# A change to a kernel

A Trainium2 kernel in Tile. Each change is traced through the code before it is run; then its result is given, and at the end why.

## The inputs

The reference program's inputs, by name, type and shape:

~~~text
x: float32 [625, 768]
src: int32 [20625]
dst: int32 [20625]
L0_gnn_W: float32 [768, 768]
L0_gnn_b: float32 [768]
L0_ffn_norm1_w: float32 [768]
L0_ffn_norm3_w: float32 [768]
L0_ffn_gate_w: float32 [8, 768]
L0_ffn_w1: float32 [8, 1024, 768]
L0_ffn_b1: float32 [8, 1024]
L0_ffn_w2: float32 [8, 768, 1024]
L0_ffn_b2: float32 [8, 768]
L0_ffn_w3: float32 [8, 1024, 768]
L0_ffn_b3: float32 [8, 1024]
L0_ffn_fc1_w: float32 [2048, 768]
L0_ffn_fc1_b: float32 [2048]
L0_ffn_fc2_w: float32 [768, 2048]
L0_ffn_fc2_b: float32 [768]
L1_gnn_W_fc: float32 [64, 64]
L1_gnn_attn_l: float32 [12, 64]
L1_gnn_attn_r: float32 [12, 64]
L1_gnn_W_res: float32 [64, 64]
L1_ffn_norm_w: float32 [768]
L1_ffn_router_w: float32 [8, 768]
L1_ffn_gate_w: float32 [8, 1536, 768]
L1_ffn_up_w: float32 [8, 1536, 768]
L1_ffn_down_w: float32 [8, 768, 1536]
~~~

## The kernel

This version passes the check below. Parts that the changes do not touch are left out, as marked.

~~~python
import numpy as np
import concourse.bass as bass
import concourse.tile as tile
from concourse import mybir
from concourse.bass import ds
from concourse.masks import make_identity
F32 = mybir.dt.float32
F16 = mybir.dt.float16
BF16 = mybir.dt.bfloat16
I32 = mybir.dt.int32
U32 = mybir.dt.uint32
AF = mybir.ActivationFunctionType
OP = mybir.AluOpType
AX = mybir.AxisListType
PSUM = bass.MemoryType.PSUM
ENG = mybir.EngineType
P = 128
N = 625
T = 5
NT = T * P
D = 768
C6 = D // P
HF = D // 2
H = 12
DH = 64
NE = 8
EDGES = 20625
ECH = 162
SLACK = 8
WS = 256.0
IWS = 1.0 / WS
RT8 = 8.0 ** 0.5
CAPS = [256, 192, 176, 160, 152, 152, 136, 128]
SLOTS = sum(CAPS)
BASES = [sum(CAPS[:r]) for r in range(NE)]
OVF0 = 4096.0
ROWS = NT + P
def blocks_of(caps):
    out = []
    for r, cap in enumerate(caps):
        out.append([(o, min(P, cap - o)) for o in range(0, cap, P)])
    return out
class Kern:
    def __init__(self, tc, A, caps=None, slack=SLACK):
        self.tc, self.nc, self.A = tc, tc.nc, A
        self.caps = list(caps or CAPS)
        self.bases = [sum(self.caps[:r]) for r in range(NE)]
        self.slots = sum(self.caps)
        self.blocks = blocks_of(self.caps)
        self.block_ids, n = [], 0
        for b in self.blocks:
            self.block_ids.append(list(range(n, n + len(b))))
            n += len(b)
        self.nb = n
        self.slack = slack
    def bcast(self, ap, shape, axis):
        for a in sorted(axis if isinstance(axis, (list, tuple)) else [axis]):
            ap = ap.unsqueeze(a)
        return ap.to_broadcast(shape)
    def rsqrt(self, pool, v, n):
        nc = self.nc
        sh = pool.tile([P, n], I32, name="rq_i")
        nc.vector.tensor_scalar(sh, v.bitcast(I32), 1, None, op0=OP.logical_shift_right)
        y = pool.tile([P, n], I32, name="rq_y")
        nc.vector.tensor_scalar(y, sh, -1.0, float(0x5F3759DF), op0=OP.mult, op1=OP.add)
        cur = y.bitcast(F32)
        for _ in range(4):
            a = pool.tile([P, n], F32, name="rq_a")
            nc.vector.tensor_tensor(a, cur, cur, op=OP.mult)
            b = pool.tile([P, n], F32, name="rq_b")
            nc.vector.scalar_tensor_tensor(b, a, -0.5, v, op0=OP.mult, op1=OP.mult)
            nxt = pool.tile([P, n], F32, name="rq_c")
            nc.vector.scalar_tensor_tensor(nxt, b, 1.5, cur, op0=OP.add, op1=OP.mult)
            cur = nxt
        return cur
    def stats(self, pool, x, mv):
        nc = self.nc
        st = pool.tile([P, 2, 6], F32, name="bn")
        for i in range(2):
            nc.vector.bn_stats(st[:, i, :], x[:, i * HF:(i + 1) * HF])
        nc.vector.bn_aggr(mv, st)
    def split_w(self, st, h, l):
        nc = self.nc
        nc.scalar.activation(h, st, AF.Copy, scale=WS)
        nc.vector.scalar_tensor_tensor(l, st, WS, h, op0=OP.mult, op1=OP.subtract)
    def to_T(self, ps, tag, x, t, th, tl):
        nc = self.nc
        for g in range(2):
            pt = ps.tile([P, 512], F32, name=tag)
            for c in range(3):
                k = 3 * g + c
                nc.tensor.transpose(pt[:, c * P:(c + 1) * P], x[:, k * P:(k + 1) * P], self.idf)
            v = pt[:, :3 * P].rearrange("p (c n) -> p c n", c=3)
            hh = th[:, 3 * g:3 * g + 3, t * P:(t + 1) * P]
            nc.scalar.activation(hh, v, AF.Copy)
            nc.vector.tensor_tensor(tl[:, 3 * g:3 * g + 3, t * P:(t + 1) * P], v, hh, op=OP.subtract)
    def row(self, name, i):
        a = self.A["rows"]
        t = self.rows.tile([P, D], F32, name="row")
        self.nc.sync.dma_start(t, a[i:i + 1, :].to_broadcast([P, D]))
        return t
    def consts(self, pool):
        nc = self.nc
        self.idf = pool.tile([P, P], F32, name="idf")
        make_identity(nc, self.idf)
        self.idh = pool.tile([P, P], F16, name="idh")
        nc.vector.tensor_copy(self.idh, self.idf)
        w = self.slots + P
        self.iota = pool.tile([P, w], F16, name="iota")
        nc.gpsimd.iota(self.iota, pattern=[[1, w]], base=0, channel_multiplier=0,
                       allow_small_or_imprecise_dtypes=True)
        self.pidx = pool.tile([P, 1], F32, name="pidx")
        nc.gpsimd.iota(self.pidx, pattern=[[0, 1]], base=0, channel_multiplier=1,
                       allow_small_or_imprecise_dtypes=True)
        self.iof = pool.tile([P, P], F32, name="iof")
        nc.gpsimd.iota(self.iof, pattern=[[1, P]], base=0, channel_multiplier=0,
                       allow_small_or_imprecise_dtypes=True)
        self.ones_h = pool.tile([P, P], F16, name="ones_h")
        nc.vector.memset(self.ones_h, 1.0)
        self.ones_f = pool.tile([P, P], F32, name="ones_f")
        nc.vector.memset(self.ones_f, 1.0)
        self.tri = pool.tile([P, P], F16, name="tri")
        nc.vector.tensor_scalar(self.tri, self.iof, self.pidx, None, op0=OP.is_gt)
        self.last = pool.tile([P, 1], F32, name="last")
        nc.vector.tensor_scalar(self.last, self.pidx, float(N - (T - 1) * P), None, op0=OP.is_lt)
        self.dummy = pool.tile([P, 1], F32, name="dummy")
        nc.vector.tensor_scalar(self.dummy, self.pidx, float(NT), None, op0=OP.add)
        self.ndummy = pool.tile([P, 1], F32, name="ndummy")
        nc.vector.tensor_scalar(self.ndummy, self.dummy, -1.0, None, op0=OP.mult)
        self.lt8 = pool.tile([P, NE, NE], F32, name="lt8")
        for e in range(NE):
            nc.vector.tensor_scalar(self.lt8[:, e, :], self.iof[:, :NE], float(e), None, op0=OP.is_lt)
        self.capt = pool.tile([P, 2, NE], F32, name="capt")
# ... lines 134 to 136 left out
        self.step = pool.tile([P, T], F32, name="step")
        for j in range(T):
            nc.vector.memset(self.step[:, j:j + 1], float(P * j))
    def gnn0(self):
        tc, nc, A = self.tc, self.nc, self.A
        X = self.X
        with tc.tile_pool(name="g0", bufs=1) as g0, \
                tc.tile_pool(name="g0s", bufs=2) as sm, \
                tc.tile_pool(name="g0p", bufs=2, space=PSUM) as ps:
            C = g0.tile([P, T, NT], F32, name="C")
            e_i = g0.tile([P, 2, ECH], I32, name="e_i")
# ... lines 148 to 150 left out
            e_f = g0.tile([P, 2, ECH], F32, name="e_f")
            nc.vector.tensor_copy(e_f, e_i)
            wst = []
            for j in range(3):
                w = self.wst.tile([P, 2 * D], F32, name="wst")
# ... lines 156 to 158 left out
            mv = g0.tile([P, T, 2], F32, name="mv")
            for t in range(T):
                self.stats(sm, X[:, t, :], mv[:, t, :])
            ve = g0.tile([P, T], F32, name="ve")
            nc.vector.tensor_scalar(ve, mv[:, :, 1], 1e-5, None, op0=OP.add)
            r0 = self.rsqrt(sm, ve, T)
            xTh = g0.tile([P, C6, NT], F16, name="xTh")
            xTl = g0.tile([P, C6, NT], F16, name="xTl")
            for t in range(T):
                xl = sm.tile([P, D], F32, name="xl")
# ... lines 169 to 171 left out
            Wh = g0.tile([P, C6, D], F16, name="Wh")
            Wl = g0.tile([P, C6, D], F16, name="Wl")
# ... lines 174 to 176 left out
            hf = g0.tile([P, T, D], F32, name="hf")
            for t in range(T):
                for g in range(2):
                    ph = ps.tile([P, 512], F32, name="tp")
# ... lines 181 to 188 left out
            deg = g0.tile([P, T], F32, name="deg")
# ... lines 190 to 198 left out
            for k in range(ECH):
                os_ = sm.tile([P, NT], F16, name="os", bufs=4)
                nc.vector.tensor_scalar(os_, self.iota[:, :NT], e_f[:, 0, k:k + 1], None, op0=OP.is_equal)
                for t in range(spans[k][0], spans[k][1] + 1):
                    od = sm.tile([P, P], F16, name="od", bufs=4)
                    nc.vector.tensor_scalar(od, self.iota[:, t * P:(t + 1) * P], e_f[:, 1, k:k + 1], None,
                                            op0=OP.is_equal)
                    if k == first[t]:
                        pc[t] = ps.tile([P, 2, 512], F32, name="pc")
# ... lines 208 to 213 left out
            dsum = g0.tile([P, 1], F32, name="dsum")
            nc.vector.tensor_reduce(dsum, deg, axis=AX.X, op=OP.add)
            pt = ps.tile([P, 512], F32, name="tp")
            nc.tensor.matmul(pt[:, :1], self.ones_f, dsum, start=True, stop=True)
            miss = g0.tile([P, 1], F32, name="miss")
            nc.vector.tensor_scalar(miss, pt[:, :1], float(EDGES), float(ECH), op0=OP.not_equal, op1=OP.mult)
            miss_i = g0.tile([P, 1], I32, name="miss_i")
# ... lines 221 to 223 left out
            with tc.If(todo > 0):
                nc.vector.memset(C, 0.0)
                nc.vector.memset(deg, 0.0)
                with tc.For_i(0, todo, 1) as k:
                    os_ = sm.tile([P, NT], F16, name="os", bufs=4)
                    nc.vector.tensor_scalar(os_, self.iota[:, :NT], e_f[:, 0, ds(k, 1)], None, op0=OP.is_equal)
                    for t in range(T):
                        od = sm.tile([P, P], F16, name="od", bufs=4)
                        nc.vector.tensor_scalar(od, self.iota[:, t * P:(t + 1) * P], e_f[:, 1, ds(k, 1)], None,
                                                op0=OP.is_equal)
                        pcg = ps.tile([P, 2, 512], F32, name="pc")
# ... lines 235 to 242 left out
            CTh = g0.tile([P, T, NT], F16, name="CTh")
            CTl = g0.tile([P, T, NT], F16, name="CTl")
            for s in range(T):
                for g in range(2):
                    nn = 3 if g == 0 else 2
                    pt = ps.tile([P, 512], F32, name="tp")
# ... lines 249 to 254 left out
            dg1 = g0.tile([P, T], F32, name="dg1")
            nc.vector.tensor_scalar(dg1, deg, 1.0, None, op0=OP.add)
            dinv = self.rsqrt(sm, dg1, T)
            gh = g0.tile([P, T, D], F16, name="gh")
            gl = g0.tile([P, T, D], F16, name="gl")
# ... lines 260 to 264 left out
            for t in range(T):
                po = ps.tile([P, 2, 512], F32, name="pc")
# ... lines 267 to 271 left out
                for i, (lhs, rhs, s) in enumerate(todo_mm):
                    for g in range(2):
                        nc.tensor.matmul(po[:, g, :HF], lhs, rhs[:, s, g * HF:(g + 1) * HF],
                                         start=i == 0, stop=i == len(todo_mm) - 1)
                xv = X[:, t, :].rearrange("p (g n) -> p g n", g=2)
                nc.vector.scalar_tensor_tensor(xv, po[:, :, :HF], dinv[:, t:t + 1], xv,
                                               op0=OP.mult, op1=OP.add)
    def attention(self, xfT):
        tc, nc, A = self.tc, self.nc, self.A
        X = self.X
        xTh, xTl = xfT
        w1n = self.row("norm1", 1)
        w3n = self.row("norm3", 2)
        with tc.tile_pool(name="at", bufs=1) as at, \
                tc.tile_pool(name="ats", bufs=2) as sm, \
                tc.tile_pool(name="atp", bufs=2, space=PSUM) as ps:
            mv = at.tile([P, T, 2], F32, name="mv")
            for t in range(T):
                self.stats(sm, X[:, t, :], mv[:, t, :])
            ve = at.tile([P, T], F32, name="ve")
            nc.vector.tensor_scalar(ve, mv[:, :, 1], 1e-5, None, op0=OP.add)
            r1 = self.rsqrt(sm, ve, T)
            v2 = at.tile([P, T], F32, name="v2")
            nc.vector.tensor_tensor(v2, r1, r1, op=OP.mult)
            nc.vector.tensor_tensor(v2, v2, mv[:, :, 1], op=OP.mult)
            nc.vector.tensor_scalar(v2, v2, 1e-5, None, op0=OP.add)
            r2 = self.rsqrt(sm, v2, T)
            r2s = at.tile([P, T], F32, name="r2s")
            nc.vector.tensor_scalar(r2s, r2, 1.0 / RT8, None, op0=OP.mult)
            XL = at.tile([P, T, D], F32, name="XL")
            nat = at.tile([P, T, H, 3 * DH], F16, name="nat")
            KA = at.tile([P, H, NT], F16, name="KA")
            KB = at.tile([P, H, NT], F16, name="KB")
            for t in range(T):
                nc.vector.tensor_scalar(XL[:, t, :], X[:, t, :], mv[:, t, 0:1], r1[:, t:t + 1],
                                        op0=OP.subtract, op1=OP.mult)
                xn = sm.tile([P, D], F32, name="xn")
                nc.vector.scalar_tensor_tensor(xn, XL[:, t, :], r2s[:, t:t + 1], w1n, op0=OP.mult, op1=OP.mult)
                xv = xn.rearrange("p (h d) -> p h d", h=H)
                nc.scalar.activation(nat[:, t, :, :DH], xv, AF.Copy)
                nc.vector.tensor_tensor(nat[:, t, :, DH:2 * DH], xv, nat[:, t, :, :DH], op=OP.subtract)
                nc.gpsimd.tensor_copy(nat[:, t, :, 2 * DH:], nat[:, t, :, :DH])
                for o, K in ((0, KA), (DH, KB)):
                    for g in range(3):
                        pt = ps.tile([P, 4, 2 * P], F16, name="pt")
                        for j in range(4):
                            nc.tensor.transpose(pt[:, j, :P], nat[:, t, 4 * g + j, o:o + P], self.idh)
                        dst = K[:, 4 * g:4 * g + 4, t * P:(t + 1) * P]
                        if o == 0:
                            nc.scalar.activation(dst, pt[:, :, :P], AF.Copy)
                        else:
                            nc.vector.tensor_copy(dst, pt[:, :, :P])
            ssq = at.tile([P, T], F32, name="ssq")
            for t in range(T):
                tb = slice(t * P, (t + 1) * P)
                acc = ps.tile([P, H, DH], F32, name="acc", bufs=1)
                den = sm.tile([P, H], F32, name="den")
                for h in range(H):
                    s = ps.tile([P, 1024], F32, name="s")
                    for a, b in ((0, 512), (512, N)):
                        nc.tensor.matmul(s[:, a:b], KA[:, h, tb], KA[:, h, a:b], start=True, stop=False)
                        nc.tensor.matmul(s[:, a:b], KB[:, h, tb], KA[:, h, a:b], start=False, stop=True)
                    nm = sm.tile([P, 1], F32, name="nm", bufs=4)
                    nc.vector.tensor_reduce(nm, s[:, :N], axis=AX.X, op=OP.max, negate=True)
                    pr = sm.tile([P, N], F32, name="pr", bufs=3)
                    nc.scalar.activation(pr, s[:, :N], AF.Exp, bias=nm, accum_out=den[:, h:h + 1])
                    PTh = sm.tile([P, T, P], F16, name="PTh", bufs=3)
                    PTl = sm.tile([P, T, P], F16, name="PTl", bufs=3)
                    for g in range(2):
                        ks = (0, 1, 2) if g == 0 else (3, 4)
                        pt = ps.tile([P, 4, P], F32, name="pt")
                        for j, k in enumerate(ks):
                            n = min(P, N - k * P)
                            nc.tensor.transpose(pt[:n, j, :], pr[:, k * P:k * P + n], self.idf)
                        for lo, m, n in ((0, 3, P),) if g == 0 else ((3, 1, P), (4, 1, N - 4 * P)):
                            src = pt[:n, lo - 3 * g:lo - 3 * g + m, :]
                            nc.scalar.activation(PTh[:n, lo:lo + m, :], src, AF.Copy)
                            nc.vector.tensor_tensor(PTl[:n, lo:lo + m, :], src, PTh[:n, lo:lo + m, :],
                                                    op=OP.subtract)
                    for k in range(T):
                        n = min(P, N - k * P)
                        vh, vl = nat[:n, k, h, :DH], nat[:n, k, h, DH:2 * DH]
                        o = acc[:, h, :]
                        nc.tensor.matmul(o, PTh[:n, k, :], vh, start=k == 0, stop=False)
                        nc.tensor.matmul(o, PTh[:n, k, :], vl, start=False, stop=False)
                        nc.tensor.matmul(o, PTl[:n, k, :], vh, start=False, stop=k == T - 1)
                rd = sm.tile([P, H], F32, name="rd")
                nc.vector.reciprocal(rd, den)
                nc.vector.tensor_scalar(rd, rd, RT8, None, op0=OP.mult)
                for h in range(H):
                    hs = slice(h * DH, (h + 1) * DH)
                    nc.vector.scalar_tensor_tensor(XL[:, t, hs], acc[:, h, :], rd[:, h:h + 1], XL[:, t, hs],
                                                   op0=OP.mult, op1=OP.add)
                nc.gpsimd.tensor_tensor(X[:, t, :], X[:, t, :], XL[:, t, :], op=OP.add)
                junk = sm.tile([P, D], F32, name="junk")
                nc.scalar.activation(junk, XL[:, t, :], AF.Square, accum_out=ssq[:, t:t + 1])
                self.normed(sm, ps, "pt", XL[:, t, :], ssq[:, t:t + 1], 1e-5, w3n, t, xTh, xTl)
    def normed(self, sm, ps, tag, x, ssq, eps, wrow, t, xTh, xTl):
        nc = self.nc
        ms = sm.tile([P, 1], F32, name="ms")
        nc.vector.tensor_scalar(ms, ssq, 1.0 / D, eps, op0=OP.mult, op1=OP.add)
        r = self.rsqrt(sm, ms, 1)
        xf = sm.tile([P, D], F32, name="xf")
        nc.vector.scalar_tensor_tensor(xf, x, r[:, 0:1], wrow, op0=OP.mult, op1=OP.mult)
        nc.gpsimd.dma_start(self.xf_d[t * P:(t + 1) * P, :], xf)
        self.to_T(ps, tag, xf, t, xTh, xTl)
    def route(self, key, sm, xfT, ps):
        tc, nc, A = self.tc, self.nc, self.A
        xTh, xTl = xfT
        R = {}
        big = self.rt
        def tl(shape, dt=F32, name="x"):
            return big.tile(shape, dt, name="rt_" + name)
        gst = tl([P, C6, NE], F32, "gst")
        nc.sync.dma_start(gst, A["gate_" + key])
        gw = tl([P, C6, 2, NE], F16, "gw")
        nc.scalar.activation(gw[:, :, 0, :], gst, AF.Copy, scale=WS)
        nc.vector.scalar_tensor_tensor(gw[:, :, 1, :], gst, WS, gw[:, :, 0, :], op0=OP.mult, op1=OP.subtract)
        lg = tl([P, T, NE], F32, "lg")
        pl = ps.tile([P, T, 2, NE], F32, name="xt")
# ... lines 392 to 399 left out
        nc.vector.tensor_reduce(mx, lg, axis=AX.X, op=OP.max)
# ... lines 401 to 404 left out
        nc.vector.tensor_reduce(sm_, pe, axis=AX.X, op=OP.add)
# ... lines 406 to 426 left out
        pp = ps.tile([P, T + 1, NE], F32, name="xt")
# ... lines 428 to 440 left out
        nc.vector.tensor_reduce(rank, cube, axis=AX.X, op=OP.add)
# ... lines 442 to 452 left out
        nc.vector.tensor_reduce(order, cube2, axis=AX.X, op=OP.add)
# ... lines 454 to 463 left out
        nc.vector.tensor_reduce(nblk, steps, axis=AX.X, op=OP.add)
        nc.vector.tensor_tensor(cube, self.lt8, self.bcast(nblk, [P, NE, NE], 1), op=OP.mult)
        ovb = tl([P, NE], F32, "ovb")
        nc.vector.tensor_reduce(ovb, cube, axis=AX.X, op=OP.add)
        ovt = tl([P, 1], F32, "ovt")
        nc.vector.tensor_reduce(ovt, nblk, axis=AX.X, op=OP.add)
# ... lines 470 to 473 left out
        nc.vector.tensor_scalar(diff, ovb, float(P), OVF0, op0=OP.mult, op1=OP.add)
        nc.vector.tensor_tensor(diff, diff, capE, op=OP.subtract)
        nc.vector.tensor_tensor(diff, diff, baseE, op=OP.subtract)
        slot = tl([P, T, NE], F32, "slot")
# ... lines 478 to 481 left out
        nc.vector.tensor_tensor(slot, slot, ge, op=OP.add)
# ... lines 483 to 505 left out
        pi = ps.tile([P, self.nb, 6], F32, name="xt")
        for i, (k, t) in enumerate([(k, t) for k in range(2) for t in range(T)]):
            selb = big.tile([P, self.slots + P], BF16, name="rt_selb", bufs=1)
# ... lines 509 to 533 left out
    def x_of(self, R, suf, blocks, ids, cap):
        nc, ps = self.nc, self.eps
        xh = self.xp.tile([P, C6, max(self.caps)], F16, name="xh")
        xl = self.xp.tile([P, C6, max(self.caps)], F16, name="xl")
        for (o, n), b in zip(blocks, ids):
            xg = self.xp.tile([P, D], F32, name="xg")
# ... lines 540 to 542 left out
            for g in range(2):
                pt = ps.tile([P, 3, P], F32, name="xt")
# ... lines 545 to 551 left out
    def weights(self, src, n):
        st = self.wst.tile([P, 2 * D], F32, name="wst")
        h = self.whl.tile([P, 2 * D], F16, name="wh")
        l = self.whl.tile([P, 2 * D], F16, name="wl")
        self.nc.sync.dma_start(st[:, :n], src)
        self.split_w(st[:, :n], h[:, :n], l[:, :n])
        return h, l
    def stage1(self, key, e, x, cap):
        nc, A, ps = self.nc, self.A, self.eps
        xh, xl = x
        w13, nf = A["w13_" + key], {"0": 8, "1": 12}[key]
        bt = None
        if key == "0":
            bt = self.ex.tile([P, 22], F32, name="bt")
            nc.sync.dma_start(bt, A["bias_0"][ds(e, 1)].rearrange("o p n -> (o p) n"))
            nc.vector.tensor_scalar(bt[:, 8:16], bt[:, 8:16], WS, None, op0=OP.mult)
        hh = self.ex.tile([P, 12, max(self.caps)], F16, name="hh")
        hl = self.ex.tile([P, 12, max(self.caps)], F16, name="hl")
        for f in range(nf):
            wh, wl = self.weights(w13[ds(e, 1), f].rearrange("o p n -> (o p) n"), 2 * D)
            pa = ps.tile([P, 2, 256], F32, name="ag")
# ... lines 573 to 579 left out
            si = self.ex.tile([P, max(self.caps)], F32, name="si", bufs=3)
            hp = self.ex.tile([P, max(self.caps)], F32, name="hp", bufs=3)
# ... lines 582 to 592 left out
    def stage2(self, key, e, h, cap):
        nc, A, ps = self.nc, self.A, self.eps
        hh, hl, bt = h
        nf = {"0": 8, "1": 12}[key]
        yT = self.ex.tile([P, C6, max(self.caps)], F32, name="yT")
        for d in range(C6):
            wh, wl = self.weights(A["w2_" + key][ds(e, 1), d].rearrange("o p n -> (o p) n"), nf * P)
            py = ps.tile([P, 2, 256], F32, name="ag")
# ... lines 601 to 612 left out
    def put_y(self, R, suf, yT, blocks, ids):
        nc, ps = self.nc, self.eps
        for (o, n), b in zip(blocks, ids):
            pt = ps.tile([P, 8, P], F32, name="big")
            for c in range(C6):
                nc.tensor.transpose(pt[:n, c, :], yT[:, c, o:o + n], self.idf)
            yr = self.ex.tile([P, D], F32, name="yr", bufs=3)
            nc.scalar.activation(yr[:n, :], pt[:n, :C6, :].rearrange("p c n -> p (c n)"), AF.Copy,
                                 scale=R["ws" + suf][:n, b:b + 1])
            nc.gpsimd.indirect_dma_start(
                out=self.acc_d, out_offset=bass.IndirectOffsetOnAxis(ap=R["si" + suf][:n, b:b + 1], axis=0),
                in_=yr[:n, :], in_offset=None, compute_op=OP.add)
    def experts(self, key, R, acc_d):
        tc, nc, A = self.tc, self.nc, self.A
        self.acc_d = acc_d
        regs = [nc.values_load(R["order_i"][0:1, r:r + 1], engines=[ENG.SP], min_val=0, max_val=NE - 1,
                               skip_runtime_bounds_check_because="ranks are a permutation of the experts")
                for r in range(NE)]
        x = self.x_of(R, "", self.blocks[0], self.block_ids[0], self.caps[0])
        for r in range(NE):
            h = self.stage1(key, regs[r], x, self.caps[r])
            if r + 1 < NE:
                x = self.x_of(R, "", self.blocks[r + 1], self.block_ids[r + 1], self.caps[r + 1])
            yT = self.stage2(key, regs[r], h, self.caps[r])
            self.put_y(R, "", yT, self.blocks[r], self.block_ids[r])
        big = self.rt
        def tl(shape, dt=F32, name="x"):
            return big.tile(shape, dt, name="rt_" + name)
        ctr = tl([P, 1], F32, "ctr")
        nc.vector.memset(ctr, 0.0)
        n_ov = nc.values_load(R["ovt_i"][0:1, 0:1], min_val=0, max_val=24,
                              skip_runtime_bounds_check_because="a count of blocks of tokens")
        with tc.For_i(0, n_ov, 1) as _:
            a = tl([P, NE], F32, "oa")
            nc.vector.tensor_tensor(a, ctr.to_broadcast([P, NE]), R["ovb"], op=OP.is_ge)
            b = tl([P, NE], F32, "ob")
            nc.vector.tensor_tensor(b, R["ovb"], R["nblk"], op=OP.add)
            nc.vector.tensor_tensor(b, ctr.to_broadcast([P, NE]), b, op=OP.is_lt)
            nc.vector.tensor_tensor(a, a, b, op=OP.mult)
            nc.vector.tensor_tensor(a, a, self.iof[:, :NE], op=OP.mult)
            e_f = tl([P, 1], F32, "oe")
            nc.vector.tensor_reduce(e_f, a, axis=AX.X, op=OP.add)
            e_i = tl([P, 1], I32, "oei")
            nc.vector.tensor_copy(e_i, e_f)
            e = nc.values_load(e_i[0:1, 0:1], engines=[ENG.SP], min_val=0, max_val=NE - 1,
                               skip_runtime_bounds_check_because="an expert's number")
            off = tl([P, 1], F32, "oo")
            nc.vector.tensor_scalar(off, ctr, -float(P), -OVF0, op0=OP.mult, op1=OP.add)
            rel = tl([P, 2, T], F32, "orel")
            nc.vector.tensor_scalar(rel, R["sk"], off, None, op0=OP.add)
            so = tl([P, 2, T, P], BF16, "osel")
            for k in range(2):
                for t in range(T):
                    nc.vector.tensor_scalar(so[:, k, t, :], self.iota[:, :P], rel[:, k, t:t + 1], None,
                                            op0=OP.is_equal)
            pi = self.eps.tile([P, 1, 6], F32, name="xt")
            for i, (k, t) in enumerate([(k, t) for k in range(2) for t in range(T)]):
                nc.tensor.matmul(pi[:, 0, :], so[:, k, t, :], R["info"][:, k, t, :], start=i == 0, stop=i == 2 * T - 1)
            self.slot_info(tl, R, pi, 1, "o")
            xo = self.x_of(R, "o", [(0, P)], [0], P)
            ho = self.stage1(key, e, xo, P)
            yo = self.stage2(key, e, ho, P)
            self.put_y(R, "o", yo, [(0, P)], [0])
            nc.vector.tensor_scalar(ctr, ctr, 1.0, None, op0=OP.add)
    def shared(self, sm, xfT, acc_d):
        tc, nc, A, ps = self.tc, self.nc, self.A, self.eps
        X = self.X
        xTh, xTl = xfT
        with tc.tile_pool(name="sh", bufs=1) as sh, tc.tile_pool(name="shs", bufs=2) as ss:
            fb = sh.tile([P, 16], F32, name="fb")
            nc.sync.dma_start(fb, A["fc1_b"])
            b2 = self.row("fc2_b", 3)
            F2h = sh.tile([P, 16, D], F16, name="F2h")
            F2l = sh.tile([P, 16, D], F16, name="F2l")
            zh = sh.tile([P, 16, NT], F16, name="zh")
            zl = sh.tile([P, 16, NT], F16, name="zl")
            half = NT // 2
            for f2 in range(8):
                wh, wl = self.weights(A["fc1"][f2], 2 * D)
                for j in range(2):
                    f = 2 * f2 + j
                    pz = ps.tile([P, 1024], F32, name="big")
# ... lines 695 to 702 left out
                    zf = ss.tile([P, NT], F32, name="zf", bufs=1)
# ... lines 704 to 708 left out
                st = self.wst.tile([P, 2 * D], F32, name="wst")
# ... lines 710 to 712 left out
            for t in range(T):
                tb = slice(t * P, (t + 1) * P)
                po = ps.tile([P, 1024], F32, name="big")
# ... lines 716 to 723 left out
                xb = ss.tile([P, D], F32, name="xb", bufs=1)
# ... lines 725 to 729 left out
    def layer0_ffn(self):
        tc, nc = self.tc, self.nc
        with tc.tile_pool(name="l0", bufs=1) as l0:
            self.xf_d = tc.dram_tile([NT, D], F32, name="xf0_d")
            acc_d = tc.dram_tile([ROWS, D], F32, name="acc_d")
            with tc.tile_pool(name="zz", bufs=1) as zp:
                zz = zp.tile([P, D], F32, name="zz")
                nc.vector.memset(zz, 0.0)
                nc.gpsimd.dma_start(acc_d[NT:, :], zz)
            with tc.tile_pool(name="xfT", bufs=1) as xp:
                xTh = xp.tile([P, C6, NT], F16, name="xTh")
                xTl = xp.tile([P, C6, NT], F16, name="xTl")
                self.attention((xTh, xTl))
                self.dump("xf", self.xf_d)
                with tc.tile_pool(name="rt0", bufs=1) as self.rt, \
                        tc.tile_pool(name="xp0", bufs=2) as self.xp, \
                        tc.tile_pool(name="ps0", bufs=2, space=PSUM) as self.eps:
                    R = self.route("0", None, (xTh, xTl), self.eps)
                    self.shared(None, (xTh, xTl), acc_d)
                    with tc.tile_pool(name="ex0", bufs=2) as self.ex:
                        self.experts("0", R, acc_d)
            for t in range(T):
                nc.sync.dma_start(self.X[:, t, :], acc_d[t * P:(t + 1) * P, :])
    def dump(self, name, src):
        if name in self.A:
            self.nc.sync.dma_start(self.A[name], src)
    def dump_tok(self, name, X):
        if name in self.A:
            for t in range(T):
                self.nc.sync.dma_start(self.A[name][t * P:(t + 1) * P, :], X[:, t, :])
    def gnn1(self):
        tc, nc, A = self.tc, self.nc, self.A
        X = self.X
        with tc.tile_pool(name="g1", bufs=1) as g1, \
                tc.tile_pool(name="g1s", bufs=2) as sm, \
                tc.tile_pool(name="g1p", bufs=2, space=PSUM) as ps:
            C = g1.tile([P, T, NT], F32, name="C")
            nc.sync.dma_start(C, self.C_d)
            gw_ = tc.tile_pool(name="g1w", bufs=1)
            gw = gw_.__enter__()
            BD = gw.tile([P, C6, 260], F32, name="BD")
            wf = g1.tile([DH, 2, DH], F32, name="wf")
            att = g1.tile([DH, 2 * H], F32, name="att")
# ... lines 773 to 776 left out
            wt = g1.tile([P, 2, DH], F32, name="wt")
            for i in range(2):
                nc.sync.dma_start(wt[i * DH:(i + 1) * DH, :, :], A["wt"])
            pw = ps.tile([P, 512], F32, name="pt")
# ... lines 781 to 788 left out
            Bh = gw.tile([P, C6, 260], F16, name="Bh")
            Bl = gw.tile([P, C6, 260], F16, name="Bl")
            nc.scalar.activation(Bh, BD, AF.Copy, scale=WS)
            nc.vector.scalar_tensor_tensor(Bl, BD, WS, Bh, op0=OP.mult, op1=OP.subtract)
            MK = g1.tile([P, T, NT], BF16, name="MK")
            nc.vector.tensor_scalar(MK, C, 0.0, -1e30, op0=OP.is_equal, op1=OP.mult)
            mv = g1.tile([P, T, 2], F32, name="mv")
            xTh = gw.tile([P, C6, NT], F16, name="xTh")
            xTl = gw.tile([P, C6, NT], F16, name="xTl")
            FTP = g1.tile([P, T, H * (DH + 1) + P], F32, name="FTP")
            RES = g1.tile([P, T, D], F32, name="RES")
            a12 = g1.tile([P, T, 2, H], F32, name="a12")
            nc.vector.memset(FTP[:, :, H * (DH + 1):], 0.0)
            def fv(t):
                return FTP[:, t, :H * (DH + 1)].rearrange("p (h d) -> p h d", h=H)
            for t in range(T):
                self.stats(sm, X[:, t, :], mv[:, t, :])
                ve = sm.tile([P, 1], F32, name="ve")
                nc.vector.tensor_scalar(ve, mv[:, t, 1:2], 1e-5, None, op0=OP.add)
                r = self.rsqrt(sm, ve, 1)
                xl = sm.tile([P, D], F32, name="xl")
# ... lines 810 to 812 left out
                for c in range(C6):
                    pf = ps.tile([P, 512], F32, name="pf")
# ... lines 815 to 823 left out
            gb_, gt_ = tc.tile_pool(name="g1b", bufs=1), tc.tile_pool(name="g1t", bufs=2)
            gb, gt = gb_.__enter__(), gt_.__enter__()
            a1T = g1.tile([H, NT], F32, name="a1T")
            for g in range(2):
                pt = ps.tile([P, 512], F32, name="pt")
# ... lines 829 to 832 left out
            amx = g1.tile([H, 1], F32, name="amx")
            nc.vector.tensor_reduce(amx, a1T, axis=AX.X, op=OP.max)
            sel = gb.tile([H, H, P], F32, name="sel")
            nc.vector.tensor_copy(sel, self.bcast(self.idf[:H, :H], [H, H, P], 2))
            am = g1.tile([H, H], F32, name="am")
            nc.vector.tensor_scalar(am, self.idf[:H, :H], amx, None, op0=OP.mult)
            pm = ps.tile([P, 512], F32, name="pt")
            nc.tensor.matmul(pm[:, :H], self.ones_f[:H, :], am, start=True, stop=True)
            amb = g1.tile([P, H], F32, name="amb")
            nc.vector.tensor_copy(amb, pm[:, :H])
            p2 = g1.tile([P, T, H], F32, name="p2")
# ... lines 844 to 849 left out
            AR = gb.tile([P, H, NT], F32, name="AR")
            amax = g1.tile([P, T, H], F32, name="amax")
            kk = g1.tile([P, T, H], F32, name="kk")
            bi = g1.tile([P, T, H], F32, name="bi")
            ek = g1.tile([P, T, H], F32, name="ek")
            half = NT // 2
            for h in range(H):
                for g in range(2):
                    pt = ps.tile([P, 512], F32, name="pt")
# ... lines 859 to 861 left out
                for t in range(T):
                    junk = gt.tile([P, NT], F32, name="junk")
# ... lines 864 to 870 left out
            for t in range(T):
                for h in range(H):
                    ex = gt.tile([P, NT], F32, name="ex", bufs=3)
                    nc.scalar.activation(ex, AR[:, h, :], AF.Exp, scale=0.8, bias=bi[:, t, h:h + 1])
                    em = gt.tile([P, NT], F32, name="em", bufs=3)
                    nc.vector.scalar_tensor_tensor(em, ex, ek[:, t, h:h + 1], C[:, t, :], op0=OP.max, op1=OP.mult)
                    eT = gt.tile([P, T, P], F32, name="eT", bufs=3)
                    for g in range(2):
                        ss = (0, 1, 2) if g == 0 else (3, 4)
                        pt = ps.tile([P, 512], F32, name="pt")
# ... lines 881 to 884 left out
                    if h % 4 == 0:
                        pa = ps.tile([P, 4, P], F32, name="pa")
# ... lines 887 to 889 left out
                    rd = sm.tile([P, 1], F32, name="rd", bufs=4)
# ... lines 891 to 898 left out
    def layer1_ffn(self):
        tc, nc, A = self.tc, self.nc, self.A
        X = self.X
        out = A["out"]
        with tc.tile_pool(name="l1", bufs=1) as l1:
            self.xf_d = tc.dram_tile([NT, D], F32, name="xf1_d")
            zz = l1.tile([P, D], F32, name="zz")
# ... lines 906 to 908 left out
            with tc.tile_pool(name="xfT1", bufs=1) as xp:
                xTh = xp.tile([P, C6, NT], F16, name="xTh")
                xTl = xp.tile([P, C6, NT], F16, name="xTl")
                with tc.tile_pool(name="rt1", bufs=1) as self.rt, \
                        tc.tile_pool(name="ex1", bufs=2) as self.ex, \
                        tc.tile_pool(name="xp1", bufs=2) as self.xp, \
                        tc.tile_pool(name="ps1", bufs=2, space=PSUM) as self.eps:
                    with tc.tile_pool(name="l1s", bufs=2) as sm:
                        mv = l1.tile([P, T, 2], F32, name="mv")
                        for t in range(T):
                            self.stats(sm, X[:, t, :], mv[:, t, :])
                            ve = sm.tile([P, 1], F32, name="ve")
                            nc.vector.tensor_scalar(ve, mv[:, t, 1:2], 1e-5, None, op0=OP.add)
                            r = self.rsqrt(sm, ve, 1)
                            xl = sm.tile([P, D], F32, name="xl")
                            nc.vector.tensor_scalar(xl, X[:, t, :], mv[:, t, 0:1], r[:, 0:1],
                                                    op0=OP.subtract, op1=OP.mult)
                            nc.gpsimd.tensor_tensor(X[:, t, :], X[:, t, :], xl, op=OP.add)
                            nc.gpsimd.dma_start(out[t * P:(t + 1) * P, :], X[:, t, :])
                            ssq = sm.tile([P, 1], F32, name="ssq")
                            junk = sm.tile([P, D], F32, name="junk")
                            nc.scalar.activation(junk, xl, AF.Square, accum_out=ssq)
                            self.normed(sm, self.eps, "xt", xl, ssq, 1e-6, wn, t, xTh, xTl)
                    R = self.route("1", None, (xTh, xTl), self.eps)
                    self.experts("1", R, out)
    def body(self, stop=None):
        tc, nc = self.tc, self.nc
        with tc.tile_pool(name="const", bufs=1) as cp, \
                tc.tile_pool(name="rows", bufs=2) as self.rows, \
                tc.tile_pool(name="wst", bufs=3) as self.wst, \
                tc.tile_pool(name="whl", bufs=4) as self.whl:
            self.consts(cp)
            self.X = cp.tile([P, T, D], F32, name="X")
            self.C_d = tc.dram_tile([P, T, NT], F32, name="C_d")
            self.gnn0()
            self.dump_tok("x1", self.X)
            if stop == "gnn0":
                return
            self.layer0_ffn()
            self.dump_tok("x2", self.X)
            if stop == "l0":
                return
            self.gnn1()
            self.dump_tok("x3", self.X)
            if stop == "gnn1":
                return
            self.layer1_ffn()
# ... lines 956 to 986 left out
def kernel(**inputs):
    import concourse.bacc as bacc
    from concourse.bass_utils import run_bass_kernel_spmd
    arrays = layout({k: np.asarray(v) for k, v in inputs.items()})
    nc = bacc.Bacc("TRN2", target_bir_lowering=False, num_devices=1)
    A = {n: nc.dram_tensor(n, a.shape, mybir.dt.from_np(a.dtype), kind="ExternalInput").ap()
         for n, a in arrays.items()}
    A["out"] = nc.dram_tensor("out", (ROWS, D), F32, kind="ExternalOutput").ap()
    with tile.TileContext(nc) as tc:
        Kern(tc, A).body()
    r = run_bass_kernel_spmd(nc, [arrays], core_ids=[0])
    return r.results[0]["out"][:N]
~~~

## The check

Each version is built for the chip and then run in the instruction-level simulator with its race detector on. The run must end, and the outputs must be finite and agree with the reference within bounds. A version can fail by a data race, a semaphore race, a deadlock, NaN or inf, wrong values, a read of memory that it has not written, or a refusal by the build. The simulator fills memory that was never written with NaN and refuses most reads of bytes that still belong to an earlier tile. Tile gives a tile its slot at its first write; tiles of one tag take their slots in the order in which the code first writes them, while other ready work may be reordered; a deadlock over slots is found when the kernel is built. The race detector takes semaphore waits and drains, with what follows from them, as order. Queue order serves between TensorE's matmuls and transposes, except in the row-tile case below; on another engine it does not order a compute instruction's write after an earlier compute instruction's read, whatever the distance. It also counts as data races, when nothing orders them, two engines on one PSUM bank and 32-partition quadrant, reads included; two matmuls from different row tiles of one tiling mode into one bank and quadrant; and two Pool instructions in which different Q7 cores both read or both write the same 16 partitions, the cores being counted from each operand's start partition. A wait on an engine's compute instruction covers its earlier compute instructions. Most reads of SBUF or PSUM bytes last written under another tensor's name are refused, padding included.

## Change 1, to the kernel above

~~~diff
--- before.py
+++ after.py
@@ -64,7 +64,7 @@
         y = pool.tile([P, n], I32, name="rq_y")
         nc.vector.tensor_scalar(y, sh, -1.0, float(0x5F3759DF), op0=OP.mult, op1=OP.add)
         cur = y.bitcast(F32)
-        for _ in range(4):
+        for _ in range(3):
             a = pool.tile([P, n], F32, name="rq_a")
             nc.vector.tensor_tensor(a, cur, cur, op=OP.mult)
             b = pool.tile([P, n], F32, name="rq_b")
@@ -288,29 +288,27 @@
             mv = at.tile([P, T, 2], F32, name="mv")
             for t in range(T):
                 self.stats(sm, X[:, t, :], mv[:, t, :])
-            ve = at.tile([P, T], F32, name="ve")
-            nc.vector.tensor_scalar(ve, mv[:, :, 1], 1e-5, None, op0=OP.add)
-            r1 = self.rsqrt(sm, ve, T)
-            v2 = at.tile([P, T], F32, name="v2")
-            nc.vector.tensor_tensor(v2, r1, r1, op=OP.mult)
-            nc.vector.tensor_tensor(v2, v2, mv[:, :, 1], op=OP.mult)
-            nc.vector.tensor_scalar(v2, v2, 1e-5, None, op0=OP.add)
-            r2 = self.rsqrt(sm, v2, T)
-            r2s = at.tile([P, T], F32, name="r2s")
-            nc.vector.tensor_scalar(r2s, r2, 1.0 / RT8, None, op0=OP.mult)
+            ve = at.tile([P, 2, T], F32, name="ve")
+            nc.vector.tensor_scalar(ve[:, 0, :], mv[:, :, 1], 1e-5, None, op0=OP.add)
+            nc.vector.tensor_scalar(ve[:, 1, :], mv[:, :, 1], 8.0 * (1.0 + 1e-5), 8.0 * 1e-10,
+                                    op0=OP.mult, op1=OP.add)
+            rr = self.rsqrt(at, ve.rearrange("p a t -> p (a t)"), 2 * T)
+            r1, r2 = rr[:, :T], rr[:, T:]
             XL = at.tile([P, T, D], F32, name="XL")
             nat = at.tile([P, T, H, 3 * DH], F16, name="nat")
             KA = at.tile([P, H, NT], F16, name="KA")
             KB = at.tile([P, H, NT], F16, name="KB")
-            for t in range(T):
-                nc.vector.tensor_scalar(XL[:, t, :], X[:, t, :], mv[:, t, 0:1], r1[:, t:t + 1],
+            pr3 = at.tile([P, 3, NT], F32, name="pr3")
+            nc.gpsimd.memset(pr3[:, :, N:], 0.0)
+            for t in range(T):
+                xn = sm.tile([P, D], F32, name="xn")
+                nc.vector.tensor_scalar(xn, X[:, t, :], mv[:, t, 0:1], r2[:, t:t + 1],
                                         op0=OP.subtract, op1=OP.mult)
-                xn = sm.tile([P, D], F32, name="xn")
-                nc.vector.scalar_tensor_tensor(xn, XL[:, t, :], r2s[:, t:t + 1], w1n, op0=OP.mult, op1=OP.mult)
+                nc.vector.tensor_tensor(xn, xn, w1n, op=OP.mult)
                 xv = xn.rearrange("p (h d) -> p h d", h=H)
                 nc.scalar.activation(nat[:, t, :, :DH], xv, AF.Copy)
                 nc.vector.tensor_tensor(nat[:, t, :, DH:2 * DH], xv, nat[:, t, :, :DH], op=OP.subtract)
-                nc.gpsimd.tensor_copy(nat[:, t, :, 2 * DH:], nat[:, t, :, :DH])
+                nc.scalar.activation(nat[:, t, :, 2 * DH:], xv, AF.Copy)
                 for o, K in ((0, KA), (DH, KB)):
                     for g in range(3):
                         pt = ps.tile([P, 4, 2 * P], F16, name="pt")
@@ -321,52 +319,74 @@
                             nc.scalar.activation(dst, pt[:, :, :P], AF.Copy)
                         else:
                             nc.vector.tensor_copy(dst, pt[:, :, :P])
+            for t in range(T):
+                nc.vector.tensor_scalar(XL[:, t, :], X[:, t, :], mv[:, t, 0:1], r1[:, t:t + 1],
+                                        op0=OP.subtract, op1=OP.mult)
             ssq = at.tile([P, T], F32, name="ssq")
-            for t in range(T):
+            units = [(t, h) for t in range(T) for h in range(H)]
+            st = {}
+            def scores(i):
+                t, h = units[i]
                 tb = slice(t * P, (t + 1) * P)
-                acc = ps.tile([P, H, DH], F32, name="acc", bufs=1)
-                den = sm.tile([P, H], F32, name="den")
-                for h in range(H):
-                    s = ps.tile([P, 1024], F32, name="s")
-                    for a, b in ((0, 512), (512, N)):
-                        nc.tensor.matmul(s[:, a:b], KA[:, h, tb], KA[:, h, a:b], start=True, stop=False)
-                        nc.tensor.matmul(s[:, a:b], KB[:, h, tb], KA[:, h, a:b], start=False, stop=True)
-                    nm = sm.tile([P, 1], F32, name="nm", bufs=4)
-                    nc.vector.tensor_reduce(nm, s[:, :N], axis=AX.X, op=OP.max, negate=True)
-                    pr = sm.tile([P, N], F32, name="pr", bufs=3)
-                    nc.scalar.activation(pr, s[:, :N], AF.Exp, bias=nm, accum_out=den[:, h:h + 1])
-                    PTh = sm.tile([P, T, P], F16, name="PTh", bufs=3)
-                    PTl = sm.tile([P, T, P], F16, name="PTl", bufs=3)
-                    for g in range(2):
-                        ks = (0, 1, 2) if g == 0 else (3, 4)
-                        pt = ps.tile([P, 4, P], F32, name="pt")
-                        for j, k in enumerate(ks):
-                            n = min(P, N - k * P)
-                            nc.tensor.transpose(pt[:n, j, :], pr[:, k * P:k * P + n], self.idf)
-                        for lo, m, n in ((0, 3, P),) if g == 0 else ((3, 1, P), (4, 1, N - 4 * P)):
-                            src = pt[:n, lo - 3 * g:lo - 3 * g + m, :]
-                            nc.scalar.activation(PTh[:n, lo:lo + m, :], src, AF.Copy)
-                            nc.vector.tensor_tensor(PTl[:n, lo:lo + m, :], src, PTh[:n, lo:lo + m, :],
-                                                    op=OP.subtract)
-                    for k in range(T):
-                        n = min(P, N - k * P)
-                        vh, vl = nat[:n, k, h, :DH], nat[:n, k, h, DH:2 * DH]
-                        o = acc[:, h, :]
-                        nc.tensor.matmul(o, PTh[:n, k, :], vh, start=k == 0, stop=False)
-                        nc.tensor.matmul(o, PTh[:n, k, :], vl, start=False, stop=False)
-                        nc.tensor.matmul(o, PTl[:n, k, :], vh, start=False, stop=k == T - 1)
-                rd = sm.tile([P, H], F32, name="rd")
-                nc.vector.reciprocal(rd, den)
-                nc.vector.tensor_scalar(rd, rd, RT8, None, op0=OP.mult)
-                for h in range(H):
-                    hs = slice(h * DH, (h + 1) * DH)
-                    nc.vector.scalar_tensor_tensor(XL[:, t, hs], acc[:, h, :], rd[:, h:h + 1], XL[:, t, hs],
-                                                   op0=OP.mult, op1=OP.add)
-                nc.gpsimd.tensor_tensor(X[:, t, :], X[:, t, :], XL[:, t, :], op=OP.add)
-                junk = sm.tile([P, D], F32, name="junk")
-                nc.scalar.activation(junk, XL[:, t, :], AF.Square, accum_out=ssq[:, t:t + 1])
-                self.normed(sm, ps, "pt", XL[:, t, :], ssq[:, t:t + 1], 1e-5, w3n, t, xTh, xTl)
-    def normed(self, sm, ps, tag, x, ssq, eps, wrow, t, xTh, xTl):
+                s = ps.tile([P, 1024], F32, name="s")
+                for a, b in ((0, 512), (512, N)):
+                    nc.tensor.matmul(s[:, a:b], KA[:, h, tb], KA[:, h, a:b], start=True, stop=False)
+                    nc.tensor.matmul(s[:, a:b], KB[:, h, tb], KA[:, h, a:b], start=False, stop=True)
+                nm = sm.tile([P, 1], F32, name="nm", bufs=4)
+                nc.vector.tensor_reduce(nm, s[:, :N], axis=AX.X, op=OP.max, negate=True)
+                if h == 0:
+                    st["den", t] = sm.tile([P, H], F32, name="den")
+                pr = pr3[:, i % 3, :]
+                nc.scalar.activation(pr[:, :N], s[:, :N], AF.Exp, bias=nm, accum_out=st["den", t][:, h:h + 1])
+            def flip(i):
+                pr = pr3[:, i % 3, :]
+                PTh = sm.tile([P, T, P], F16, name="PTh", bufs=3)
+                PTl = sm.tile([P, T, P], F16, name="PTl", bufs=3)
+                for lo, m in ((0, 3), (3, 2)):
+                    pt = ps.tile([P, 4, P], F32, name="pt")
+                    for j in range(m):
+                        nc.tensor.transpose(pt[:, j, :], pr[:, (lo + j) * P:(lo + j + 1) * P], self.idf)
+                    nc.scalar.activation(PTh[:, lo:lo + m, :], pt[:, :m, :], AF.Copy)
+                    nc.vector.tensor_tensor(PTl[:, lo:lo + m, :], pt[:, :m, :], PTh[:, lo:lo + m, :],
+                                            op=OP.subtract)
+                st["pt", i] = PTh, PTl
+            def mix(i):
+                t, h = units[i]
+                PTh, PTl = st.pop(("pt", i))
+                if h % 4 == 0:
+                    st["acc"] = ps.tile([P, 4, DH], F32, name="acc")
+                o = st["acc"][:, h % 4, :]
+                for k in range(T):
+                    vh, vl = nat[:, k, h, :DH], nat[:, k, h, DH:2 * DH]
+                    nc.tensor.matmul(o, PTh[:, k, :], vh, start=k == 0, stop=False)
+                    nc.tensor.matmul(o, PTh[:, k, :], vl, start=False, stop=False)
+                    nc.tensor.matmul(o, PTl[:, k, :], vh, start=False, stop=k == T - 1)
+                if h % 4 == 3:
+                    rd = sm.tile([P, 4], F32, name="rd")
+                    nc.vector.reciprocal(rd, st["den", t][:, h - 3:h + 1])
+                    nc.vector.tensor_scalar(rd, rd, RT8, None, op0=OP.mult)
+                    for g in range(4):
+                        hs = slice((h - 3 + g) * DH, (h - 2 + g) * DH)
+                        nc.vector.scalar_tensor_tensor(XL[:, t, hs], st["acc"][:, g, :], rd[:, g:g + 1],
+                                                       XL[:, t, hs], op0=OP.mult, op1=OP.add)
+                if h == H - 1:
+                    junk = sm.tile([P, D], F32, name="junk", bufs=1)
+                    nc.scalar.activation(junk, XL[:, t, :], AF.Square, accum_out=ssq[:, t:t + 1])
+                    st["xf", t] = self.normed(sm, XL[:, t, :], ssq[:, t:t + 1], 1e-5, w3n, t)
+                    nc.gpsimd.tensor_tensor(X[:, t, :], X[:, t, :], XL[:, t, :], op=OP.add)
+            n = len(units)
+            for i in range(n + 6):
+                if i < n:
+                    scores(i)
+                if 0 <= i - 1 < n:
+                    flip(i - 1)
+                if 0 <= i - 2 < n:
+                    mix(i - 2)
+                j = i - 6
+                if j >= 0 and units[j][1] == H - 1:
+                    t = units[j][0]
+                    self.to_T(ps, "pt", st.pop(("xf", t)), t, xTh, xTl)
+    def normed(self, sm, x, ssq, eps, wrow, t):
         nc = self.nc
         ms = sm.tile([P, 1], F32, name="ms")
         nc.vector.tensor_scalar(ms, ssq, 1.0 / D, eps, op0=OP.mult, op1=OP.add)
@@ -374,7 +394,7 @@
         xf = sm.tile([P, D], F32, name="xf")
         nc.vector.scalar_tensor_tensor(xf, x, r[:, 0:1], wrow, op0=OP.mult, op1=OP.mult)
         nc.gpsimd.dma_start(self.xf_d[t * P:(t + 1) * P, :], xf)
-        self.to_T(ps, tag, xf, t, xTh, xTl)
+        return xf
     def route(self, key, sm, xfT, ps):
         tc, nc, A = self.tc, self.nc, self.A
         xTh, xTl = xfT
@@ -928,7 +948,8 @@
                             ssq = sm.tile([P, 1], F32, name="ssq")
                             junk = sm.tile([P, D], F32, name="junk")
                             nc.scalar.activation(junk, xl, AF.Square, accum_out=ssq)
-                            self.normed(sm, self.eps, "xt", xl, ssq, 1e-6, wn, t, xTh, xTl)
+                            xf = self.normed(sm, xl, ssq, 1e-6, wn, t)
+                            self.to_T(self.eps, "xt", xf, t, xTh, xTl)
                     R = self.route("1", None, (xTh, xTl), self.eps)
                     self.experts("1", R, out)
     def body(self, stop=None):
~~~

### Trace

1. The hunks in order.
 (a) `rsqrt` goes from four Newton trips to three. Its tags are `rq_i`, `rq_y`, `rq_a`, `rq_b` and `rq_c`.
 (b) In `attention`, `ve` becomes `[P, 2, T]`, `v2` and `r2s` go, and one call `self.rsqrt(at, ..., 2 * T)` replaces two calls on `sm`. `r1` and `r2` become slices of `rr`.
 (c) `pr3` `[P, 3, NT]` is new in `at`, with a Pool memset of its columns 625 to 639. `xn` is built straight from `X`. The third part of `nat` moves from Pool to ScalarE.
 (d) `XL` is written in a later loop.
 (e) The head loop becomes `scores`, `flip` and `mix`, skewed by one and two units. `acc` becomes `[P, 4, DH]` with the pool's two bufs, and `junk` gets one buf.
 (f) `normed` returns `xf`. `to_T` runs four units after `mix` in attention, and at once in `layer1_ffn`.

2. Precision of three trips. The seed's relative error is about 3.4e-2. Newton squares it with a factor of 1.5: 1.8e-3, then 4.6e-6, then about 3e-11, which is below fp32 rounding. Forming the seed through the fp32 ALU rounds an integer near 1.6e9 by at most about 64, a shift of about 1e-5 in the seed, harmless. Three trips suffice.

3. The combined formula. Formerly the scale was r1·rsqrt(r1²·v + e)/sqrt(8) with r1² = 1/(v + e). That equals 1/sqrt(8·(v + e·v + e²)), i.e. 8v(1 + 1e-5) + 8e-10 under the root, exactly the new `ve[:, 1, :]`. The view `p a t -> p (a t)` is contiguous, ten columns, and both halves are written before it is read. `rr[:, :T]` is r1 and `rr[:, T:]` is r2. Values agree.

4. Which slots does the `rsqrt` call now use? The pool is `tc.tile_pool(name="at", bufs=1)`, and the tiles inside `rsqrt` name no `bufs` of their own, so each tag has one slot. The trips by hand:
 - `rq_i` and `rq_y` are one tile each, and `cur` is `y`.
 - Trip 0: `rq_a#0` is written from `y`, `rq_b#0` from `rq_a#0`, and `rq_c#0` by `scalar_tensor_tensor(nxt, b, 1.5, cur, ...)` with `cur = y`. Nothing contends. Now `cur = rq_c#0`.
 - Trip 1: `rq_a#1` needs the slot of `rq_a#0`, whose last reader was trip 0's `b` instruction, so it is free. `rq_b#1` takes over from `rq_b#0`, last read by trip 0's `nxt` instruction, also free.
 - Then `nxt = rq_c#1` is first written by an instruction whose last operand is `cur`, which is `rq_c#0`. The only `rq_c` slot belongs to `rq_c#0`. It can be released only after all its accessors, and this instruction is one of them.

5. Does anything separate the two `rq_c` tiles? The output is a fresh `pool.tile([P, n], F32, name="rq_c")` per trip, not an in-place write of `cur`. The tag is the name, the same on each trip. Every other printed call of `rsqrt` passes `sm`, opened with `bufs=2` in `gnn0`, `attention`, `gnn1` and `layer1_ffn`: there the old and new `rq_c` alternate between two slots, and trip 2 reuses the slot of `rq_c#0` after trip 1 has read it. With one slot, the trip 1 instruction needs a slot that only its own completion frees. The cycle involves a single instruction, so no reordering of other work avoids it; this slot deadlock exists on every schedule and is met when the kernel is built.

6. PSUM in the new head loop. `s` is 4 KiB, two banks by two bufs: four. `pt` is 2 KiB in both shapes (4·256 fp16 or 4·128 fp32): two. `acc` at 1 KiB is padded to a bank, by two: two. The total is eight banks, which fits. The four groups of an `acc` tile follow one another: unit h finishes with `stop` at k = 4 before h + 1 starts. As the Trainium skill's PSUM page says, a starting matmul clears bits in the bank and not data, so finished columns survive.

7. Skewed units. At i = 0 only `scores(0)` runs; at i = 1, `scores(1)` and `flip(0)`; at i = 2, `scores(2)`, `flip(1)` and `mix(0)`. `pr3[:, 2]` is written at i = 2 and `pr3[:, 0]` again at i = 3, after `flip(0)` has been traced; the tile's access history orders that write behind the transposes. At i = 59 the last `scores` runs, at 60 the last `flip`, at 61 the last `mix`, and at 65 `j = 59` gives the last `to_T`. `PTh` and `PTl` have three bufs and at most two units outstanding. `den` of t = 1 is created at i = 12 while that of t = 0 is read last at i = 13, and two bufs carry both.

8. Padding. Columns 625 to 639 of all three rows of `pr3` are zeroed under that name before any transpose, and the Exp writes only `pr[:, :N]`. Full transposes thus give zero rows for the absent keys. Those rows multiply `nat` rows 113 to 127 of the last token tile, which come from `X`'s padding rows. Whether those are finite rests on the omitted lines of `gnn0` and `layout`; nothing printed shows a fault. The Pool memset into SBUF is legal.

9. Remaining moves. The third part of `nat` gets fp16 of the same `xv`, identical to the first part. `XL` is filled before `mix` first reads it. `xf` for t is made at i = 12t + 13 and transposed at 12t + 17, before the next one at 12t + 25; two bufs suffice. `normed`'s `rsqrt` still uses `sm`. `layer1_ffn` passes the new argument list.

10. Weighing. The arithmetic, banks and skew hold as far as printed. The certain fault is `self.rsqrt(at, ...)` with one `rq_c` slot: trip 1 reads the old tile while claiming its slot. It comes ahead of any run-time behaviour, so the build should be expected to report a deadlock over slots.

Verdict before the run: it deadlocks (chance of passing: 3 in 100).

### Result

The version deadlocked.

~~~text
DeadlockException: Deadlock detected!
Tile row_5096 (needed by I-5097, InstDMACopy from kernel.py::100) is waiting for a slot of tag 'row' (without tag= or offset=, a tile's tag is its name) of pool 'rows' (bufs=2); all of that tag's slots are held by row_1926, row_1928.
Tile wst_5378 (needed by I-5381, InstDMACopy from kernel.py::576) is waiting for a slot of tag 'wst' (without tag= or offset=, a tile's tag is its name) of pool 'wst' (bufs=3); all of that tag's slots are held by wst_5190, wst_5282, wst_5374.
Tile rq_c_1977 (needed by I-1978, InstTensorScalarPtr from kernel.py::73) is waiting for a slot of tag 'rq_c' (without tag= or offset=, a tile's tag is its name) of pool 'at' (bufs=1); all of that tag's slots are held by rq_c_1971.
If the tiles on a line above must be live at the same time, raise bufs= for their tag or give some of them another tag.
  line 1016, in kernel: with tile.TileContext(nc) as tc:
~~~

## Trying a fix

Steps 4 and 5 found it: `rq_c_1977`, the trip 1 output at line 73, waits for the single slot of pool 'at' held by its own operand `rq_c_1971`. The row and wst waits are later work behind it. The call needs two `rq_c` slots; `sm` has them.

~~~diff
--- before.py
+++ after.py
@@ -293,5 +293,5 @@
             nc.vector.tensor_scalar(ve[:, 1, :], mv[:, :, 1], 8.0 * (1.0 + 1e-5), 8.0 * 1e-10,
                                     op0=OP.mult, op1=OP.add)
-            rr = self.rsqrt(at, ve.rearrange("p a t -> p (a t)"), 2 * T)
+            rr = self.rsqrt(sm, ve.rearrange("p a t -> p (a t)"), 2 * T)
             r1, r2 = rr[:, :T], rr[:, T:]
             XL = at.tile([P, T, D], F32, name="XL")
~~~

In `sm` the three `rq_c` tiles alternate between two slots. `rr` is the third; the second `rq_c` of the first `normed` takes over its slot, after the `xn` and `XL` loops have read `r1` and `r2`, so no cycle arises. Each widened tag grows only to ten 4-byte columns. What remains is a fault hidden so far: non-finite padding rows of `nat` meeting the zero rows of `PTh` and `PTl`. This looks unlikely. Chance of passing: 88 in 100.

The patched version passed the check.

The patched version passed, so one argument cures the slot cycle for the check, with three trips and the single merged `rsqrt` call kept. It gives up only the placement of the scratch and `rr` in `at`; `rr` now shares the `rq_c` slots with `normed`, whose work the code places after its readers. The doubt over padding rows did not come true in this check. The patched version was not run on a chip.

## Why change 1 failed

The deciding rule, from the code and the message: a tile read by the instruction that first writes the next tile of its tag needs a second slot. Before the change every printed call of `rsqrt` passed `sm`, opened with `bufs=2`, and that protected these lines.

On a chip. The build stops while the instructions are being ordered, so no program exists and nothing reaches a chip.

The trace in hindsight. The forecast of the trace was right, and steps 4 and 5 decided it.

The counts of step 9 hold. `mix(12t + 11)` runs at i = 12t + 13, `j = i - 6` equals 12t + 11 at i = 12t + 17, and the next `xf` comes at 12t + 25.

Step 8 left open whether the padding rows of `X` are finite, which rests on left-out lines; the patched version keeps those lines, and its pass settles the doubt for the check. That run also agrees with the three trips, the banks and the skew of steps 2, 6 and 7, though it tested none of them alone.

To carry over. When a helper that chains tiles of one tag across loop trips is handed another pool, check that pool's `bufs`: an instruction that reads the old tile while first writing the new one needs two slots or distinct tags.
